# A change to a kernel

A Trainium2 kernel in raw Bass. Each change is traced through the code before it is run; then its result is given, and at the end why.

## The inputs

From the reference program:

~~~python
kernel_name = 'mk_adaln_d1_jaxref_r4_11f3d8'
~~~

The reference program's inputs, by name, type and shape:

~~~text
L0_attn_hidden_states: float32 [4, 1024, 512]
L0_attn_q_w: float32 [512, 512]
L0_attn_q_b: float32 [512]
L0_attn_k_w: float32 [32, 512]
L0_attn_k_b: float32 [32]
L0_attn_v_w: float32 [32, 512]
L0_attn_v_b: float32 [32]
L0_attn_o_w: float32 [512, 512]
L0_attn_o_b: float32 [512]
L0_ffn_SU_ug: float32 [512]
L0_ffn_SU_dp: float32 [2048]
L0_ffn_Wscale_ug: float32 [4096]
L0_ffn_Wscale_dp: float32 [512]
L0_ffn_W_up: float32 [2048, 512]
L0_ffn_W_gate: float32 [2048, 512]
L0_ffn_W_down: float32 [512, 2048]
L0_c: float32 [4, 512]
L0_wmod: float32 [512, 3072]
~~~

## The kernel

This version passes the check below. Parts that the changes do not touch are left out, as marked.

~~~python
import concourse.bass as bass
from concourse import mybir
from contextlib import ExitStack
F32 = mybir.dt.float32
F32R = mybir.dt.float32r
ALU = mybir.AluOpType
ACT = mybir.ActivationFunctionType
AX = mybir.AxisListType
P = 128
D = 512
KT = D // P
HEADS = 16
HD = D // HEADS
# ... lines 14 to 16 left out
HALF = 512
# ... lines 18 to 25 left out
NU = len(UNITS)
# ... lines 27 to 39 left out
FIRST_PART = {qt: i for i, parts in enumerate(SLOTS) for qt, k0, _, _ in parts if qt >= 4 and k0 == 0}
# ... lines 41 to 43 left out
NORM_ROWS = {(6, 1): 0, (6, 4): 1, (6, 7): 2, (7, 1): 3, (7, 4): 4, (7, 7): 5, (8, 2): 6, (8, 6): 7}
OUT_TILES = {5: {2: 0, 6: 1}, 6: {2: 2, 6: 3}, 7: {2: 4, 6: 5}, 8: {2: 6, 6: 7}}
ROWS = {(9, 4): (0, 0), (9, 8): (0, 1), (10, 4): (0, 2), (10, 8): (0, 3), (11, 2): (1, 0), (11, 4): (1, 1), (11, 8): (1, 2), (12, 4): (1, 3)}
# ... lines 47 to 59 stand in the diff
FOLD_RING = 4
BLOCK_IN, STAT_LEFT, NORM_LEFT, CROSS_LEFT, CAST_LEFT = 7, 6, 5, 2, 1
TURNS, HADS = [(4, 6), (3, 2), (3, 4), (3, 6)], [(1, 1), (1, 3), (1, 5), (1, 7)]
# ... lines 63 to 68 left out
def side_work(H, heads):
# ... lines 70 to 80 left out
        for place, key in enumerate([("max", 1, i) for i in range(NS)] + [("max", 2, i) for i in range(NS)]):
# ... lines 82 to 88 left out
    if H - n + HEADS < heads:
# ... lines 90 to 92 left out
        if n == KV_STEP:
            units[2].insert(0, ("kv", b + 1, 0))
            units[5].insert(0, ("kv", b + 1, 1))
            units[8].append(("v", b + 1))
    for kind in ("across", "along"):
        for i, (_, at, u) in enumerate(f for f in FOLDS if f[0] == kind):
            if at == left:
                ends[u].append((kind, i))
    for kind, where in (("turn", TURNS), ("had", HADS)):
        for k, (at, u) in enumerate(where):
            if at == left:
# ... lines 104 to 112 stand in the diff
    for H in range(B * HEADS):
        begin, units, ends = side_work(H, B * HEADS)
        order += begin + [key for u in range(NU) for key in units[u] + ends[u]]
    return {key: place for place, key in enumerate(order)}
class Chain:
    def __init__(self, engine, sem):
        self.engine, self.sem, self.base, self.n = engine, sem, 0, 0
    def link(self, instruction):
        self.n += 1
        instruction.then_inc(self.sem, 1)
        self.engine.wait_ge(self.sem, self.base + self.n)
def program(nc, io, B, S):
    TT = S // P
    assert S == 2 * HALF and TT == 8 and B > 1
    x1_dram = nc.dram_tensor("x1_dram", (B, TT, P, D), F32).ap()
    gains_dram = nc.dram_tensor("gains_dram", (2, B, D), F32).ap()
    inverse_dram = nc.dram_tensor("inverse_sums_dram", (4, S), F32).ap()
    qw_dram = nc.dram_tensor("qw_split_dram", (GROUPS, P, 2, KT, P), F32).ap()
# ... lines 131 to 134 left out
    with ctx:
        def sem(name):
            return ctx.enter_context(nc.semaphore(name))
        def place(stack, name, shape, dt=F32):
            return stack.enter_context(nc.sbuf_tensor(name, shape, dt))
        banks = ctx.enter_context(nc.psum_tensor("banks", [P, 8, HALF], F32))
        K = dict(
            ident=place(ctx, "ident", [P, P]), had=place(ctx, "hadamard", [P, P], F32R),
            mod=place(ctx, "mod", [P, 4, KT, B]), eps=place(ctx, "eps", [P, 1]), scratch=place(ctx, "scratch", [P, 1]),
            su=place(ctx, "signs", [P, KT + FT]), sug=place(ctx, "scale_upgate", [P, 2, FT]),
        )
        with ExitStack() as s:
            A = dict(
                ht=place(s, "h_t_split", [P, 2, KT, S], F32R), x=place(s, "x", [P, TT, D]),
                kvw=place(s, "kvw_split", [P, 2, KT, P], F32R), kv=place(s, "kv", [P, S]),
# ... lines 150 to 154 left out
                x1xr=place(s, "x1_and_residual", [P, 4, D]), ga=place(s, "gain_row", [P, D]),
# ... lines 156 to 158 left out
                sums=place(s, "sums", [P, 2, S // HD]), st6=place(s, "ln_stats", [P, TT, 6]), mv=place(s, "ln_mean_var", [P, TT, 2]),
                rs=place(s, "ln_rstd", [P, 3, TT]),
# ... lines 161 to 169 left out
        with ExitStack() as s:
            place(s, "under_q_split", [P, 2 * KT * S + TT * D + 2 * KT * P + S + 2 * S + 2 * KT * P + 2 * HALF + HALF])
            Z = dict(q_split=place(s, "q_weights_split", [P, 2, KT, D], F32R))
# ... lines 173 to 193 left out
def layer_norm_statistics(nc, dve, chain, T, b, t):
    dve.wait_ge(T["x_in"][t], 16 * (b + 1))
    tiles = len(T["x_in"])
    last = nc.vector.bn_stats(T["st6"][:, t, :], T["x"][:, t, :])
    if t == tiles - 1:
        chain.link(last)
        for n in range(tiles):
            last = nc.vector.bn_aggr(T["mv"][:, n, :], T["st6"][:, n, :])
        last.then_inc(T["stats_ready"], 1)
def layer_norm_deviations(nc, act, T, eps, b):
    act.wait_ge(T["stats_ready"], b + 1)
    nc.scalar.activation(T["rs"][:, 0, :], T["mv"][:, :, 1], ACT.Sqrt, bias=eps[:]).then_inc(T["sd_ready"], 1)
def layer_norm_inverses(nc, dve, chain, T, b):
    rs = T["rs"]
    dve.wait_ge(T["sd_ready"], b + 1)
    chain.link(nc.vector.reciprocal(rs[:, 1, :], rs[:, 0, :]))
    nc.vector.scalar_tensor_tensor(out=rs[:, 2, :], in0=T["mv"][:, :, 0], scalar=-1.0, in1=rs[:, 1, :],
                                   op0=ALU.mult, op1=ALU.mult).then_inc(T["rs_ready"], 1)
def layer_norm_rows(nc, act, T, b, t, done="xn_ready"):
    act.wait_ge(T["rs_ready"], b + 1)
    nc.scalar.activation(T["x"][:, t, :], T["x"][:, t, :], ACT.Identity, bias=T["rs"][:, 2, t:t + 1],
                         scale=T["rs"][:, 1, t:t + 1]).then_inc(T[done], 1)
def phase(nc, io, dram, B, S, sem, banks, K, A, W, Z, F):
    TT = S // P
    ALL = B * HEADS
    BLOCKS = B * S // HALF
    STEPS = BLOCKS * FT
    x1_dram, gains_dram, inverse_dram, qw_dram = dram["x1"], dram["gains"], dram["inverse"], dram["qw"]
# ... lines 222 to 228 stand in the diff
    ht, pr, qw, qb, qs, qst, kv, m1, nm, mr = (A[n] for n in ("ht", "pr", "qw", "qb", "qs", "qst", "kv", "m1", "nm", "mr"))
    oraw, sums, og4, ot, x1xr, masked_scores = (A[n] for n in ("oraw", "sums", "og4", "ot", "x1xr", "masked_scores"))
    x, x_in, xn_ready = T["x"], T["x_in"], T["xn_ready"]
    og, on = og4[:, 0:3, :], og4[:, 3, :]
    x1, xr = x1xr[:, 0:2, :], x1xr[:, 2:4, :]
# ... lines 234 to 236 left out
    up_bank, gate_bank, acc = banks[:, 0:2, :], banks[:, 2:4, :], banks[:, 4:8, :]
    def lent(buffer, first, k, n):
        return buffer[:, first:first + k * n].rearrange("p (k n) -> p k n", k=k)
# ... lines 240 to 258 stand in the diff
    ht_lo, kst_ready = sem("ht_lo"), sem("kst_ready")
    qw_in, q_hi = sem("qw_in"), sem("q_hi")
    q_loaded = [sem(f"q_loaded{n}") for n in range(4)]
    m_loaded = [sem(f"m_loaded{n}") for n in range(4)]
    side_full, side_free = ([sem(f"{name}{n}") for n in range(SLOTS_SIDE)] for name in ("side_full", "side_free"))
    nm_ready, scored, exped, masked = sem("nm_ready"), sem("scored"), sem("exped"), sem("masked")
    sums_inverted, inverse_out, inverse_in = sem("sums_inverted"), sem("inverse_out"), sem("inverse_in")
    pv_done, o_copied = sem("pv_done"), [sem("o_copied0"), sem("o_copied1")]
    gathered, group_taken = [sem("gathered0"), sem("gathered1")], sem("group_taken")
    group_scaled, group_hi, group_normed = sem("group_scaled"), sem("group_hi"), sem("group_normed")
    dve_step = sem("dve_step")
    small_in, had_ready = sem("ffn_small_in"), sem("had_ready")
    across_in, raw_in, again_in = sem("across_in"), [sem(f"raw_in{n}") for n in range(FOLD_RING)], [sem(f"again_in{n}") for n in range(FOLD_RING)]
    fold_hi, fold_out = sem("fold_hi"), [sem(f"fold_out{n}") for n in range(2)]
    fx1_in, stats2_ready, sd2_ready, xn2_ready = sem("x1_in"), sem("stats2_ready"), sem("sd2_ready"), sem("xn2_ready")
    turned, h2_ready, crossed, hb_hi, hb_lo = sem("turned"), sem("h2_ready"), sem("crossed"), sem("hb_hi"), sem("hb_lo")
    had_done, ht2_hi, ht2_lo = sem("had_done"), sem("ht2_hi"), sem("ht2_lo")
    ug_in, d_in = [sem(f"ug_in{n}") for n in range(UG_RING)], [sem(f"d_in{n}") for n in range(D_RING)]
    ug_cast, ug_ready, ug_done, silu_ready = sem("ug_cast"), sem("ug_ready"), sem("ug_done"), sem("silu_ready")
# ... lines 278 to 281 left out
        engine.wait_ge(side_free[r], len([place for place in places.values() if place % SLOTS_SIDE == r]))
# ... lines 283 to 287 left out
        r, use = slot(key)
        engine.wait_ge(side_free[r], use)
    def side_filled(engine, key):
        r, use = slot(key)
        engine.wait_ge(side_full[r], use)
        return r
    with nc.Block() as block:
        @block.sync
        def _(sp):
# ... lines 297 to 309 left out
            def gather(H):
# ... lines 311 to 318 left out
                for half in range(2):
                    sp.dma_start(og[j * HD:(j + 1) * HD, 2 * half, :], oraw[2 * half * HD:(2 * half + 1) * HD, H % 2, :]).then_inc(gathered[H % 2], 16)
            def spread_inverses(G):
                sp.wait_ge(sums_inverted, G + 1)
                sp.dma_start(inverse_dram.rearrange("j (t q) -> (j t) q", q=S // HD), sums[:, 0, :]).then_inc(inverse_out, 16)
# ... lines 324 to 328 left out
            def load_residual(b, t):
                if b * TT + t >= 2:
                    sp.wait_ge(x1_ready, b * TT + t - 1)
                sp.dma_start(xr[:, t % 2, :], io["x"][b, t]).then_inc(xr_in[t % 2], 16)
            def load_gains(b):
# ... lines 334 to 340 stand in the diff
                sp.dma_start(x1_dram[b, t], x1[:, t % 2, :]).then_inc(x1_out[t % 2], 16)
                if t + 2 < TT:
                    load_residual(b, t + 2)
            def load_rows(b, t):
                for k in range(KT):
                    side_taken(sp, ("rows", b - 1, 1, k))
                sp.dma_start(x[:, t, :], io["x"][b, t]).then_inc(x_in[t], 16)
            def load_block(blk):
# ... lines 349 to 351 left out
                if h == 0:
                    for n in range(2):
                        sp.wait_ge(x1_out[n], 16 * (b + 1) * TT // 2)
# ... lines 355 to 372 left out
            def network(g):
# ... lines 374 to 385 left out
                if g == FT - 1:
                    sp.wait_ge(x1_ready, B * TT)
                    sp.dma_start(gbw[:], gains_dram[1:2].to_broadcast([P, B, D])).then_inc(gbw_in, 16)
            def step(H):
# ... lines 390 to 400 left out
                    fetch_group(begin[0][1] + 1)
                if ALL - H == BLOCK_IN:
# ... lines 403 to 411 stand in the diff
                    load_residual(b - 1, 1)
                if b:
                    for t in OUT_TILES.get(n, {}).values():
                        store_tile(b - 1, t)
                if b == 0 and n < TT // 2 and B > 1:
                    for t in (2 * n, 2 * n + 1):
                        load_rows(1, t)
                if n >= KV_STEP and b + 2 < B:
                    for t in range(3 * (n - KV_STEP), min(TT, 3 * (n - KV_STEP) + 3)):
# ... lines 421 to 424 left out
                if left == AHEAD + 1:
                    for i in range(NS - SLOTS_SIDE, NS):
                        side_taken(sp, ("max", ALL - 1, i))
# ... lines 428 to 439 stand in the diff
                    sp.dma_start(kv_raw[:, :, r * HD:(r + 1) * HD], io["kwT"].rearrange("(k p) n -> p k n", p=P)).then_inc(kvw_in, 16)
                sp.dma_start(kv_raw[:, :, 96:P], io["vwT"].rearrange("(k p) n -> p k n", p=P)).then_inc(kvw_in, 16)
                sp.dma_start(qb[:], io["qb"][0]).then_inc(qw_in, 16)
                load_part(2)
                for r in range(3):
# ... lines 445 to 464 stand in the diff
                sp.wait_ge(qw_out, 16 * GROUPS)
                fetch_group(1)
# ... lines 467 to 488 left out
        def _(act):
            def modulate(key):
# ... lines 491 to 494 left out
                if i >= 2:
                    act.wait_ge(ht_lo, b * 2 * KT + i - 1)
                r = side_filled(act, key)
                nc.scalar.activation(kv[:, i % 2 * HALF:(i % 2 + 1) * HALF], side[:, r, :], ACT.Identity,
                                     bias=mod[:, 0, k, b:b + 1], scale=mod[:, 1, k, b:b + 1]).then_inc(side_free[r], 1)
            def keys_values(key):
# ... lines 501 to 506 stand in the diff
                r = side_filled(act, key)
                nc.scalar.activation(vs[:, key[1] % 2, :, 0:HD], side[:, r, 0:TT * HD].rearrange("p (t d) -> p t d", t=TT),
                                     ACT.Copy).then_inc(side_free[r], 1)
            def queries(key):
# ... lines 511 to 514 left out
                nc.scalar.activation(qs[:, 0, h * HALF:(h + 1) * HALF], side[:, r, :], ACT.Identity, bias=qb[:]).then_inc(q_hi, 1)
            def max_rows(key):
                r = side_filled(act, key)
                nc.scalar.activation(mr[:, key[1] % 2, :], side[0:16, r, 0:P], ACT.Copy).then_inc(side_free[r], 1)
            def load_fold(kind, i):
                if kind == "across":
                    if i == 0:
                        act.wait_ge(kst_ready, 2 * B)
                        act.dma_start(across[:], io["across"]).then_inc(across_in, 16)
                    act.dma_start(raw[:, i % FOLD_RING, :], io["w_down"].rearrange("(q j) n -> j q n", j=FT)[i]).then_inc(raw_in[i % FOLD_RING], 16)
# ... lines 525 to 556 left out
            def turn(nb, k, bank):
                b = nb // 2
                ins = nc.scalar.activation(hs[:, k, :], bank, ACT.Identity, bias=mod[:, 2, k, b:b + 1], scale=mod[:, 3, k, b:b + 1])
# ... lines 560 to 562 left out
            def deviations(nb):
# ... lines 564 to 599 left out
            def side_step(keys):
                for key in keys:
                    if key[0] == "rows":
                        modulate(key)
                    elif key[0] in ("across", "along"):
                        fold_halves(key)
                    elif key[0] == "turn":
                        r = side_filled(act, key)
                        turn(0, key[1], side[:, r, :]).then_inc(side_free[r], 1)
                    elif key[0] == "had":
                        if key[1] == 0:
                            for n in range(2):
                                act.wait_ge(fold_out[n], 16 * FT)
                        r = side_filled(act, key)
                        round_had(0, key[1], side[:, r, :])
                    elif key[0] == "kv":
                        keys_values(key)
                    elif key[0] == "v":
                        values(key)
                    elif key[0] == "q":
                        queries(key)
                    elif key[0] == "top":
                        max_rows(key)
            def evacuate(H, c):
# ... lines 624 to 626 left out
                nc.scalar.activation(oraw[:, H % 2, c * HALF:(c + 1) * HALF], obank[:, c, :], ACT.Copy).then_inc(o_copied[c], 1)
            def round_group(G, half):
                act.wait_ge(group_scaled, 2 * G + half + 1)
                at = slice(half * HALF, (half + 1) * HALF)
                nc.scalar.activation(ot[:, 0, G % GROUPS, at], on[:, at], ACT.Copy).then_inc(group_hi, 1)
            def step(H):
                b, n = divmod(H, HEADS)
                begin, units, ends = side_work(H, ALL)
                if n == ROOT_STEP and b + 1 < B:
                    layer_norm_deviations(nc, act, T, eps, b + 1)
                    nc.scalar.activation(scratch[:], eps[:], ACT.Exp)
# ... lines 638 to 640 left out
                side_step(begin)
                for u in range(NU):
                    at = H * NU + u
                    act.wait_ge(scored, at + 1)
# ... lines 645 to 652 stand in the diff
                    if u == PART_ENDS[1]:
                        evacuate(H, 0)
                    side_step(units[u])
                    if b + 1 < B:
                        if (n, u) in NORM_ROWS:
                            layer_norm_rows(nc, act, T, b + 1, NORM_ROWS[n, u])
# ... lines 659 to 662 left out
                    if (left, u) == (NORM_LEFT, 0):
                        deviations(0)
                    if left == CROSS_LEFT and u == 6:
# ... lines 666 to 696 stand in the diff
            evacuate(ALL - 1, 1)
            for g in range(STEPS):
                network(g)
        @block.gpsimd
        def _(pool):
            nc.gpsimd.memset(ident[:], 0.0).then_inc(const_step, 1)
# ... lines 703 to 705 left out
            pool.wait_ge(const_step, 4)
            nc.gpsimd.affine_select(out=ident[:], in_=ident[:], compare_op=ALU.not_equal, fill=1.0, base=0,
# ... lines 708 to 713 stand in the diff
                    for at in TRIANGLES[u]:
                        triangle = pr[:, u, at:at + P]
# ... lines 716 to 719 left out
        def _(dve):
            chain = Chain(dve, dve_step)
# ... lines 722 to 746 left out
            def split_queries(key):
                _, G, h = key
                dve.wait_ge(q_hi, 2 * G + h + 1)
                r, at = slot(key)[0], slice(h * HALF, (h + 1) * HALF)
                nc.vector.scalar_tensor_tensor(out=qs[:, 1, at], in0=side[:, r, :], scalar=qb[:], in1=qs[:, 0, at].bitcast(F32),
                                               op0=ALU.add, op1=ALU.subtract).then_inc(side_free[r], 1)
            def split_rows(key):
                _, b, h, k = key
                i, at = h * KT + k, slice(h * HALF, (h + 1) * HALF)
# ... lines 756 to 759 left out
            def stack_keys(b, h):
                at = slice(h * HALF, (h + 1) * HALF)
# ... lines 762 to 769 left out
            def add_halves(G, half):
                at = slice(half * HALF, (half + 1) * HALF)
# ... lines 772 to 775 left out
            def scale_group(G, half):
                at = slice(half * HALF, (half + 1) * HALF)
# ... lines 778 to 781 left out
            def split_group(G, half):
                at = slice(half * HALF, (half + 1) * HALF)
# ... lines 784 to 819 left out
                nc.vector.tensor_scalar(xn[:, t, :], fx1[nb % 2][:, t, :], F["mv"][:, t, 0:1], F["rs"][:, 1, t:t + 1],
                                        ALU.subtract, ALU.mult).then_inc(xn2_ready, 1)
# ... lines 822 to 835 left out
            def crossed_rest(nb, ks):
                dve.wait_ge(hb_hi, nb * KT + ks[-1] + 1)
                at = slice(ks[0], ks[-1] + 1)
# ... lines 839 to 918 left out
            def side_step(keys):
                for key in keys:
                    if key[0] == "rows":
                        split_rows(key)
                    elif key[0] == "q":
                        split_queries(key)
                    elif key[0] == "out":
                        project_tile(key)
                    elif key[0] == "along":
                        fold_rest(key)
                    elif key[0] == "shifts":
                        shifts(key)
                    elif key[0] == "had":
                        had_rest(0, key[1], side[:, slot(key)[0], :]).then_inc(side_free[slot(key)[0]], 1)
                    elif key[0] == "max":
                        reduce_slot(key)
                        if key[2] == NS - 1:
                            negate_maxima(key[1])
# ... lines 937 to 990 left out
            def split(hi, lo, raw):
                chain.link(nc.vector.tensor_copy(hi, raw))
                return nc.vector.tensor_tensor(lo, raw, hi.bitcast(F32), ALU.subtract)
            def shifts(key):
                r = side_filled(dve, key)
                for n in range(2):
                    last = nc.vector.scalar_tensor_tensor(out=mod[:, 2 + n], in0=side[:, r, n * KT * B:(n + 1) * KT * B].rearrange("p (k b) -> p k b", k=KT),
                                                          scalar=float(n), in1=su[:, 0:KT].unsqueeze(2).to_broadcast([P, KT, B]),
# ... lines 999 to 1037 stand in the diff
                chain.link(nc.vector.tensor_copy(ow[:, 0, k, :], ow_raw[:, k, :]))
                nc.vector.tensor_tensor(ow[:, 1, k, :], ow_raw[:, k, :], ow[:, 0, k, :].bitcast(F32), ALU.subtract)
            def projection_bias():
# ... lines 1041 to 1043 left out
                chain.link(nc.vector.tensor_copy(ob[2 * HD:2 * HD + 1, :], ob_raw[2 * HD:2 * HD + 1, :]))
                chain.link(nc.vector.tensor_tensor(ob[2 * HD:2 * HD + 1, :], ob_raw[2 * HD:2 * HD + 1, :],
                                                   ob[2 * HD:2 * HD + 1, :].bitcast(F32), ALU.subtract))
            def prepare(H, u):
                if (H, u) == (0, NU - 1):
                    dve.wait_ge(small_in, 80)
# ... lines 1050 to 1073 stand in the diff
                network(g)
            outputs(BLOCKS - 1)
        @block.tensor
        def _(pe):
# ... lines 1078 to 1082 left out
            def product(out, weights, moving, kts, last=True):
                for k in range(kts):
                    for a, m in ((0, 0), (0, 1), (1, 0)):
                        ins = nc.tensor.matmul(out, weights(a, k), moving(m, k), start=(k == 0 and a + m == 0),
                                               stop=(last and k == kts - 1 and a == 1))
                return ins
            def rows(key):
                _, b, h, k = key
# ... lines 1091 to 1106 stand in the diff
                product(side[:, r, :], lambda p, k: kvw[:, p, k, :],
                        lambda p, k: ht[:, p, k, h * HALF:(h + 1) * HALF], KT).then_inc(side_full[r], 1)
            def values(key):
                b = key[1]
                for h in range(2):
                    side_taken(pe, ("kv", b, h))
                r = side_slot(key)
                for t in range(TT):
                    last = nc.tensor.transpose(side[:, r, t * HD:(t + 1) * HD], kv[96:P, t * P:(t + 1) * P], ident[96:P, 96:P])
                last.then_inc(side_full[r], 1)
            def queries(key):
                _, G, h = key
                pe.wait_ge(qw_in, 32 * G + 16)
                if G == 0:
                    pe.wait_ge(q0_ready, 1)
                if G % GROUPS == 0:
                    pe.wait_ge(ht_lo, G // GROUPS * 2 * KT + (h + 1) * KT)
# ... lines 1124 to 1228 left out
            def side_step(keys):
                for key in keys:
                    if key[0] == "rows":
                        rows(key)
                    elif key[0] == "kv":
                        keys_values(key)
                    elif key[0] == "v":
                        values(key)
                    elif key[0] == "q":
                        queries(key)
                    elif key[0] == "max":
                        max_slot(key)
                    elif key[0] == "top":
                        max_top(key)
                    elif key[0] in ("across", "along"):
# ... lines 1244 to 1250 stand in the diff
                    elif key[0] == "had":
                        pe.wait_ge(hb_lo, key[1] + 1)
                        r = side_slot(key)
                        had_tile(0, key[1], side[:, r, :]).then_inc(side_full[r], 1)
                    else:
                        output(key)
            def score(H, u):
# ... lines 1258 to 1264 stand in the diff
                    pe.wait_ge(exped, at - SLOTS_SCORE + 1)
                for kt, q0, w, col in UNITS[u]:
                    last = nc.tensor.matmul(score_bank[:, at % SLOTS_SCORE, col:col + w], kst[0:98, b % 2, kt * P:(kt + 1) * P],
                                            qst[0:98, s, q0:q0 + w], start=True, stop=True)
                last.then_inc(scored, 1)
            def weigh(H, part):
                b = H // HEADS
                if part == 0:
                    pe.wait_ge(masked, H * len(TRIANGLES) + 3)
                    pe.wait_ge(exped, H * NU + PART_ENDS[0] + 1)
                    if H % HEADS == 0:
                        side_taken(pe, ("v", b))
                    for c in range(2):
# ... lines 1278 to 1284 stand in the diff
                for i, (half, u, kt, q0, w, col) in enumerate(WEIGHED[part]):
                    c = q0 // HALF
                    ends = c == part and (half, c) not in [(p[0], p[3] // HALF) for p in WEIGHED[part][i + 1:]]
                    last = nc.tensor.matmul(obank[half * 2 * HD:(half + 1) * 2 * HD, c, q0 - c * HALF:q0 - c * HALF + w],
# ... lines 1289 to 1329 stand in the diff
                    if u == (PART_ENDS[1] if H else FIRST_WEIGHED):
                        weigh(H, 0)
            weigh(ALL - 1, 1)
# ... lines 1333 to 1342 left out
def kernel(**inputs):
# ... lines 1344 to 1348 left out
    B, S, _ = x.shape
# ... lines 1350 to 1353 left out
    arrays = dict(
        x=lay(x.reshape(B, S // P, P, D)),
        cT=lay(a["c"].T.reshape(KT, P, B).transpose(1, 0, 2)),
        wmod=lay(a["wmod"]),
# ... lines 1358 to 1367 left out
    io = {k: nc.dram_tensor(f"in_{k}", v.shape, mybir.dt.from_np(v.dtype), kind="ExternalInput").ap() for k, v in arrays.items()}
    io["out"] = nc.dram_tensor("out", (B, S // P, P, D), F32, kind="ExternalOutput").ap()
# ... lines 1370 to 1372 left out
~~~

## The check

Each version is built for the chip and then run in the instruction-level simulator with its race detector on. The run must end, and the outputs must be finite and agree with the reference within bounds. A version can fail by a data race, a semaphore race, a deadlock, NaN or inf, wrong values, a read of memory that it has not written, or a refusal by the build. The simulator fills memory that was never written with NaN and refuses most reads of bytes that still belong to an earlier tile.

## Change 1, to the kernel above

~~~diff
--- before.py
+++ after.py
@@ -47,13 +47,13 @@
 KV_STEP = 13
 TOP_UNIT, FIRST_WEIGHED = 2, 6
 STACK_UNITS = (3, 7)
-PARTS = (0, 1, 2, 5, 3, 4)
-PART_BANK = {0: 0, 1: 1, 2: 2, 5: 0, 3: 6, 4: 7}
-BESIDE_MAXIMA = {("max", 0, 2 * k + 1): (5, k) for k in range(KT)}
-PART_BEHIND = {("kv", 0, 1): 2, ("top", 0): 3}
+FIRST_PARTS, LATER_PARTS = (0, 1), (2, 5, 3, 4)
+PART_ROWS = 32
+PART_BANKS = (6, 7)
+BESIDE_MAXIMA = {("max", 0, 2 * k + 1): k for k in range(KT)}
 FIRST_TOP_UNIT = 6
 SHIFTS_STEP, SHIFTS_UNIT = 1, 4
-FLOOR_STEPS, FLOORS = (2, 3), 5
+FLOOR_STEP, FLOORS = 2, 5
 PROJECTION_STEPS = (1, 5)
 FOLDS = [("across", left, u) for left, us in ((18, (4, 8)), (17, (4, 8)), (16, (4, 8)), (15, (2, 4, 6, 8)), (14, (4, 8)), (13, (4, 8)), (12, (4, 8))) for u in us]
 FOLDS += [("along", left, u) for left, us in ((10, (4, 8)), (9, (4, 8)), (8, (4, 8)), (7, (2, 4, 6, 8)), (6, (4, 8)), (5, (4, 8)), (4, (4, 8))) for u in us]
@@ -104,9 +104,8 @@
                 ends[u].append((kind, k))
     return begin, units, ends
 def side_before():
-    order = [("rows", 0, h, k) for h in range(2) for k in range(KT)]
-    order.insert(2 * KT - 1, ("q", 0, 0))
-    order += [("q", 0, 1), ("kv", 0, 0), ("kv", 0, 1)]
+    order = [("rows", 0, 0, k) for k in range(KT)] + [("rows", 0, 1, 0), ("rows", 0, 1, 1), ("q", 0, 0)]
+    order += [("rows", 0, 1, 2), ("rows", 0, 1, 3), ("kv", 0, 0), ("q", 0, 1), ("kv", 0, 1)]
     return order + [("max", 0, i) for i in range(NS)] + [("top", 0), ("v", 0)]
 def side_places(B):
     order = side_before()
@@ -222,7 +221,7 @@
     across_rows, down_rows = dram["across"], dram["down"]
     ident, had, mod, eps, scratch, su, sug = (K[n] for n in ("ident", "had", "mod", "eps", "scratch", "su", "sug"))
     T = dict(x=A["x"], st6=A["st6"], mv=A["mv"], rs=A["rs"], x_in=[sem(f"x_in{t}") for t in range(TT)],
-             stats_ready=sem("stats_ready"), sd_ready=sem("sd_ready"), rs_ready=sem("rs_ready"), xn_ready=sem("xn_ready"), first_xn=sem("first_xn"), first_last_xn=sem("first_last_xn"))
+             stats_ready=sem("stats_ready"), sd_ready=sem("sd_ready"), rs_ready=sem("rs_ready"), xn_ready=sem("xn_ready"), first_xn=sem("first_xn"))
     SLOTS_SCORE, SLOTS_SIDE = 3, 3
     score_bank, side, obank = banks[:, 0:3, :], banks[:, 3:6, :], banks[:, 6:8, :]
     ow, kvw, mask, kvb, ob, ones, kst, vs, ga = (A[n] for n in ("ow", "kvw", "mask", "kvb", "ob", "ones", "kst", "vs", "ga"))
@@ -240,19 +239,20 @@
     og_flat = og4[:].rearrange("p a s -> p (a s)")
     q_raw, q_split, ow_raw = x1xr[:], Z["q_split"], Z["ow_raw"]
     kv_raw = lent(masked_scores[:].rearrange("p a n -> p (a n)"), 0, KT, P)
-    wm = {0: lent(og_flat, 0, KT, D), 1: lent(og_flat, KT * D, KT, D), 2: Z["wm2"][:], 5: Z["wm5"][:],
-          3: lent(og_flat, 0, KT, D), 4: lent(og_flat, KT * D, KT, D)}
-    parts = {m: oraw[0:B, at, n * D:(n + 1) * D] for m, at, n in ((0, 0, 0), (1, 0, 1), (3, 1, 0), (4, 1, 1))}
-    parts.update({2: Z["gain_parts"][0:B, 0, :], 5: Z["gain_parts"][0:B, 1, :]})
-    gains, signs, sizes, wsd = Z["gains"][0:B], x1xr[0:B, 0, :], x1xr[0:B, 1, :], x1xr[0:B, 2, :]
+    wm_first = og_flat.rearrange("p (m k n) -> p m k n", m=2, k=KT)
+    wm = {0: wm_first[:, 0], 1: wm_first[:, 1], 2: Z["wm2"][:], 5: Z["wm5"][:], 3: wm_first[:, 0], 4: wm_first[:, 1]}
+    part_rows = (oraw[:, 0, 0:D], Z["gain_parts"][:, 0, :])
+    both = slice(0, PART_ROWS + B)
+    gains, signs, sizes, wsd = Z["gains"][both, 0, :], x1xr[both, 0, :], x1xr[both, 1, :], x1xr[PART_ROWS:PART_ROWS + B, 2, :]
     ob_raw, had_raw = ga[0:2 * HD + 1, :], x1xr[:, 3, 0:P]
-    ct, cs = lent(sums[:, 0, :], 0, KT, B), lent(sums[:, 1, :], 0, KT, B)
+    ct, cs = lent(sums[:, 0, :], 0, KT, B), lent(ga[:], 0, KT, PART_ROWS)
     shift_banks = banks[:, 7, 0:2 * KT * B].rearrange("p (m k b) -> p m k b", m=2, k=KT)
-    c_in, wm_in = sem("c_in"), {m: sem(f"wmod_in{m}") for m in range(6)}
+    c_in, wm_in, wm_first_in = sem("c_in"), {m: sem(f"wmod_in{m}") for m in LATER_PARTS}, [sem(f"wmod_first_in{k}") for k in range(KT)]
+    cs_clear, first_stats, first_sd, first_rs, first_pool_xn = sem("cs_clear"), sem("first_stats"), sem("first_sd"), sem("first_rs"), sem("first_pool_xn")
     kvw_in, qw_raw_in, ow_in, kvb_in, ob_in = sem("kvw_in"), sem("qw_raw_in"), sem("ow_in"), sem("kvb_in"), sem("ob_in")
     const_step, const_ready = sem("const_step"), sem("const_ready")
     silu_done, part_done, part_copied, gains_ready = sem("silu_c_done"), sem("part_done"), sem("part_copied"), sem("gains_ready")
-    shifts_done, mod_ready, kvw_hi, q0_hi = sem("shifts_done"), sem("mod_ready"), sem("kvw_hi"), sem("q0_hi")
+    shifts_done, mod_ready, kvw_hi, q0_hi, qw_hi = sem("shifts_done"), sem("mod_ready"), sem("kvw_hi"), sem("q0_hi"), sem("qw_hi")
     gains_out, kvw_ready, q0_ready, qw_split_ready, qw_out = sem("gains_out"), sem("kvw_ready"), sem("q0_ready"), sem("qw_split_ready"), sem("qw_out")
     x1_ready, xr_in, ga_in = sem("x1_ready"), [sem("xr_in0"), sem("xr_in1")], sem("ga_in")
     x1_out = [sem(f"x1_out{n}") for n in range(2)]
@@ -334,7 +334,7 @@
                 if b:
                     sp.wait_ge(x1_ready, b * TT)
                 else:
-                    sp.wait_ge(gains_out, 16)
+                    sp.wait_ge(gains_out, 32)
                 sp.dma_start(ga[:], gains_dram[0, b:b + 1].to_broadcast([P, D])).then_inc(ga_in, 16)
             def store_tile(b, t):
                 sp.wait_ge(x1_ready, b * TT + t + 1)
@@ -403,9 +403,10 @@
                     load_block(0)
                 if H:
                     gather(H - 1)
-                if H == FLOOR_STEPS[1] + 1:
+                if H == FLOOR_STEP + 1:
                     sp.wait_ge(gains_ready, 1)
-                    sp.dma_start(gains_dram.rearrange("g b n -> b g n"), gains).then_inc(gains_out, 16)
+                    for n in range(2):
+                        sp.dma_start(gains_dram[n], gains[n * PART_ROWS:n * PART_ROWS + B]).then_inc(gains_out, 16)
                 if b and n == 2:
                     load_gains(b - 1)
                     load_residual(b - 1, 0)
@@ -428,12 +429,15 @@
                     load_upgate(1)
             def begin():
                 wmv = io["wmod"].rearrange("(k p) (m n) -> m p k n", p=P, n=D)
+                wmk = io["wmod"].rearrange("(k p) (m n) -> k p m n", p=P, n=D)
                 def load_part(m):
                     sp.dma_start(wm[m], wmv[m]).then_inc(wm_in[m], 16)
                 sp.dma_start(ct, io["cT"]).then_inc(c_in, 16)
-                for m in (0, 1):
-                    load_part(m)
-                for t in range(TT):
+                for t in range(TT // 2):
+                    sp.dma_start(x[:, t, :], io["x"][0, t]).then_inc(x_in[t], 16)
+                for k in range(KT):
+                    sp.dma_start(wm_first[:, :, k, :], wmk[k, :, 0:len(FIRST_PARTS), :]).then_inc(wm_first_in[k], 16)
+                for t in range(TT // 2, TT):
                     sp.dma_start(x[:, t, :], io["x"][0, t]).then_inc(x_in[t], 16)
                 sp.dma_start(q_raw, io["qwT"].rearrange("(k p) n -> p k n", p=P)).then_inc(qw_raw_in, 16)
                 for r in range(3):
@@ -445,20 +449,21 @@
                     sp.dma_start(kvb[r * HD:(r + 1) * HD, :], io["kb"]).then_inc(kvb_in, 16)
                 sp.dma_start(kvb[96:P, :], io["vb"]).then_inc(kvb_in, 16)
                 load_part(5)
-                sp.wait_ge(part_done, 2)
+                sp.wait_ge(part_done, 1)
                 load_part(3)
+                load_part(4)
                 for h in range(2):
                     side_taken(sp, ("q", 0, h))
                 for H in range(3):
                     load_stack(H)
-                load_part(4)
-                sp.wait_ge(qw_split_ready, 1)
+                sp.wait_ge(qw_split_ready, KT)
                 for G in range(GROUPS):
                     sp.dma_start(qw_dram[G], q_split[:, :, :, G * P:(G + 1) * P].bitcast(F32)).then_inc(qw_out, 16)
                 load_max(0)
                 for to, of in ((had_raw, io["had"]), (su[:, 0:KT], io["su_ug"]), (su[:, KT:], io["su_dp"]), (sug[:], io["ws_ug"]),
                                (wsd, io["ws_dp"].to_broadcast([B, D]))):
                     sp.dma_start(to, of).then_inc(small_in, 16)
+                sp.wait_ge(part_done, 2)
                 for row in (0, 2 * HD):
                     sp.dma_start(ga[row:row + 1, :], io["ob"]).then_inc(ob_in, 16)
                 sp.dma_start(ow_raw[:], io["owT"].rearrange("(k p) n -> p k n", p=P)).then_inc(ow_in, 16)
@@ -501,6 +506,7 @@
                 h = key[2]
                 if h == 0 and key[1] == 0:
                     act.wait_ge(kvb_in, 64)
+                act.wait_ge(ht_lo, key[1] * 2 * KT + 2 * KT - 1 + h)
                 r = side_filled(act, key)
                 nc.scalar.activation(kv[:, h * HALF:(h + 1) * HALF], side[:, r, :], ACT.Identity, bias=kvb[:]).then_inc(side_free[r], 1)
             def values(key):
@@ -645,8 +651,6 @@
                     if H:
                         act.wait_ge(pv_done, (H - 1) * PARTS_OF_HEAD + (1 if u <= PART_ENDS[0] else 2))
                     nc.scalar.activation(pr[:, u, :], score_bank[:, at % SLOTS_SCORE, :], ACT.Exp, scale=SCALE).then_inc(exped, 1)
-                    if (H, u) == (0, KT):
-                        copy_part(4)
                     side_step(ends[u])
                     if u == PART_ENDS[0] and H:
                         evacuate(H - 1, 1)
@@ -666,31 +670,33 @@
                         round_crossed(0, range(KT))
                     if (left, u) == (CAST_LEFT, 5):
                         cast_upgate(0)
-            def copy_part(m):
-                act.wait_ge(part_done, PARTS.index(m) + 1)
-                nc.scalar.activation(parts[m], banks[0:B, PART_BANK[m], :], ACT.Copy).then_inc(part_copied, 1)
+            def copy_parts(n, rows):
+                act.wait_ge(part_done, n + 1)
+                nc.scalar.activation(part_rows[n][0:rows], banks[0:rows, PART_BANKS[n], :], ACT.Copy).then_inc(part_copied, 1)
+            def first_deviations(h, stats, done):
+                act.wait_ge(stats, 1)
+                at = slice(h * TT // 2, (h + 1) * TT // 2)
+                nc.scalar.activation(T["rs"][:, 0, at], T["mv"][:, at, 1], ACT.Sqrt, bias=eps[:]).then_inc(done, 1)
             act.wait_ge(c_in, 16)
-            nc.scalar.activation(cs, ct, ACT.Silu).then_inc(silu_done, 1)
-            copy_part(0)
-            layer_norm_deviations(nc, act, T, eps, 0)
-            copy_part(1)
-            for t in (TT - 2, TT - 1):
-                layer_norm_rows(nc, act, T, 0, t, "first_last_xn")
+            act.wait_ge(cs_clear, 1)
+            nc.scalar.activation(cs[:, :, 0:B], ct, ACT.Silu).then_inc(silu_done, 1)
+            first_deviations(0, first_stats, first_sd)
+            copy_parts(0, len(FIRST_PARTS) * PART_ROWS)
             act.wait_ge(mod_ready, 1)
             for key in side_before():
-                if key == ("top", 0):
-                    copy_part(5)
                 side_step([key])
-                if key == ("rows", 0, 0, 1):
+                if key == ("rows", 0, 0, 0):
+                    first_deviations(1, T["stats_ready"], T["sd_ready"])
+                if key == ("rows", 0, 0, 3):
                     act.wait_ge(qw_raw_in, 16)
                     nc.scalar.activation(qw[:, 0], q_raw[:, :, 0:P], ACT.Copy).then_inc(q0_hi, 1)
-                if key == ("rows", 0, 0, 3):
                     act.wait_ge(kvw_in, 64)
                     nc.scalar.activation(kvw[:, 0], kv_raw, ACT.Copy).then_inc(kvw_hi, 1)
                     nc.scalar.activation(scratch[:], eps[:], ACT.Exp)
                 if key == ("kv", 0, 1):
-                    copy_part(2)
-            copy_part(3)
+                    nc.scalar.activation(q_split[:, 0], q_raw, ACT.Copy).then_inc(qw_hi, 1)
+                if key == ("top", 0):
+                    copy_parts(1, len(LATER_PARTS) * PART_ROWS)
             act.wait_ge(qw_out, 16 * GROUPS)
             for H in range(ALL):
                 step(H)
@@ -708,6 +714,20 @@
                                     pattern=[[-1, P]], channel_multiplier=1).then_inc(const_ready, 1)
             nc.gpsimd.affine_select(out=mask[:, HALF - P:HALF], in_=mask[:, HALF - P:HALF], compare_op=ALU.is_ge, fill=-BIG,
                                     base=0, pattern=[[-1, P]], channel_multiplier=1).then_inc(const_ready, 1)
+            def first_rows(h, inverted):
+                pool.wait_ge(inverted, 1)
+                for t in (h * TT // 2 + 2, h * TT // 2 + 3):
+                    nc.gpsimd.tensor_scalar(x[:, t, :], x[:, t, :], T["mv"][:, t, 0:1], T["rs"][:, 1, t:t + 1],
+                                            ALU.subtract, ALU.mult).then_inc(first_pool_xn, 1)
+            first_rows(0, first_rs)
+            first_rows(1, T["rs_ready"])
+            pool.wait_ge(q0_hi, 1)
+            nc.gpsimd.tensor_tensor(qw[:, 1], q_raw[:, :, 0:P], qw[:, 0].bitcast(F32), ALU.subtract).then_inc(q0_ready, 1)
+            pool.wait_ge(kvw_hi, 1)
+            nc.gpsimd.tensor_tensor(kvw[:, 1], kv_raw, kvw[:, 0].bitcast(F32), ALU.subtract).then_inc(kvw_ready, 1)
+            pool.wait_ge(qw_hi, 1)
+            for k in range(KT):
+                nc.gpsimd.tensor_tensor(q_split[:, 1, k, :], q_raw[:, k, :], q_split[:, 0, k, :].bitcast(F32), ALU.subtract).then_inc(qw_split_ready, 1)
             for H in range(ALL):
                 for u in TRIANGLES:
                     pool.wait_ge(exped, H * NU + u + 1)
@@ -999,39 +1019,56 @@
                                                           op0=ALU.add, op1=ALU.mult)
                 last.then_inc(side_free[r], 1)
             def early():
+                nc.vector.memset(cs, 0.0).then_inc(cs_clear, 1)
                 nc.vector.memset(eps[:], EPS)
                 nc.vector.memset(obank[2 * HD:4 * HD, 0, 0:P], 0.0)
                 nc.vector.memset(kst[96:98, :, :].bitcast(F32), 1.0)
                 chain.link(nc.vector.memset(ones[:].bitcast(F32), 0.0))
                 for row in (0, 2 * HD):
                     nc.vector.memset(ones[row:row + 1, :].bitcast(F32), 1.0)
-                for t in range(TT):
-                    layer_norm_statistics(nc, dve, chain, T, 0, t)
-                layer_norm_inverses(nc, dve, chain, T, 0)
-                dve.wait_ge(T["rs_ready"], 1)
-                for t in range(TT - 2):
-                    if t == TT // 2:
-                        dve.wait_ge(shifts_done, 1)
-                        for n in range(2):
-                            last = nc.vector.tensor_scalar(mod[:, n], shift_banks[:, n], float(n), None, ALU.add)
-                        last.then_inc(mod_ready, 1)
+                first_statistics(0, range(TT // 2))
+                first_aggregates(0, first_stats)
+                first_inverses(0, first_sd, first_rs)
+                first_statistics(1, range(TT // 2, TT - 1))
+                dve.wait_ge(shifts_done, 1)
+                for n in range(2):
+                    last = nc.vector.tensor_scalar(mod[:, n], shift_banks[:, n], float(n), None, ALU.add)
+                last.then_inc(mod_ready, 1)
+                first_statistics(1, [TT - 1])
+                first_aggregates(1, T["stats_ready"])
+            def first_statistics(h, tiles):
+                for t in tiles:
+                    dve.wait_ge(x_in[t], 16)
+                    last = nc.vector.bn_stats(T["st6"][:, t, :], x[:, t, :])
+                if t % (TT // 2) == TT // 2 - 1:
+                    chain.link(last)
+            def first_aggregates(h, done):
+                for t in range(h * TT // 2, (h + 1) * TT // 2):
+                    last = nc.vector.bn_aggr(T["mv"][:, t, :], T["st6"][:, t, :])
+                last.then_inc(done, 1)
+            def first_inverses(h, deviations, done):
+                at = slice(h * TT // 2, (h + 1) * TT // 2)
+                dve.wait_ge(deviations, 1)
+                nc.vector.reciprocal(T["rs"][:, 1, at], T["rs"][:, 0, at]).then_inc(done, 1)
+                dve.wait_ge(done, 1)
+                for t in (h * TT // 2, h * TT // 2 + 1):
                     nc.vector.tensor_scalar(x[:, t, :], x[:, t, :], T["mv"][:, t, 0:1], T["rs"][:, 1, t:t + 1],
                                             ALU.subtract, ALU.mult).then_inc(T["first_xn"], 1)
-            def floor(n, stage):
-                g, out = Z["gain_parts"][0:B, n, :], gains[:, n, :]
-                if (n, stage) == (0, 0):
-                    dve.wait_ge(part_copied, PARTS.index(5) + 1)
+            def floor(stage):
+                g = part_rows[1][both]
+                if stage == 0:
+                    dve.wait_ge(part_copied, 2)
                     dve.wait_ge(small_in, 80)
-                if stage == 0:
                     chain.link(nc.vector.tensor_scalar(signs, g, 0.0, 2.0, ALU.is_ge, ALU.mult))
                 elif stage == 1:
                     chain.link(nc.vector.tensor_scalar(signs, signs, 1.0, None, ALU.subtract))
                 elif stage == 2:
                     chain.link(nc.vector.scalar_tensor_tensor(out=sizes, in0=g, scalar=-1.0, in1=g, op0=ALU.mult, op1=ALU.max))
                 elif stage == 3:
-                    chain.link(nc.vector.scalar_tensor_tensor(out=out, in0=sizes, scalar=0.25, in1=signs, op0=ALU.max, op1=ALU.mult))
-                elif n == 1:
-                    nc.vector.tensor_tensor(out, out, wsd, ALU.mult).then_inc(gains_ready, 1)
+                    chain.link(nc.vector.scalar_tensor_tensor(out=gains, in0=sizes, scalar=0.25, in1=signs, op0=ALU.max, op1=ALU.mult))
+                else:
+                    last_rows = gains[PART_ROWS:PART_ROWS + B]
+                    nc.vector.tensor_tensor(last_rows, last_rows, wsd, ALU.mult).then_inc(gains_ready, 1)
             def projection_weights(k):
                 if k == 0:
                     dve.wait_ge(ow_in, 16)
@@ -1050,24 +1087,16 @@
                     nc.vector.tensor_scalar(su[:, KT:], su[:, KT:], float(FF) ** -0.5, None, ALU.mult)
                     chain.link(nc.vector.tensor_scalar(su[:, 0:KT], su[:, 0:KT], float(D) ** -0.5, None, ALU.mult))
                     nc.vector.tensor_copy(had[:], had_raw).then_inc(had_ready, 1)
-                if H in FLOOR_STEPS and u < FLOORS:
-                    floor(FLOOR_STEPS.index(H), u)
+                if H == FLOOR_STEP and u < FLOORS:
+                    floor(u)
             early()
             before = side_before()
             for key in before:
+                side_step([key])
+                if key == ("rows", 0, 0, 0):
+                    first_inverses(1, T["sd_ready"], T["rs_ready"])
                 if key[0] == "kv":
                     stack_keys(key[1], key[2])
-                side_step([key])
-                if key == ("rows", 0, 0, 2):
-                    dve.wait_ge(q0_hi, 1)
-                    nc.vector.tensor_tensor(qw[:, 1], q_raw[:, :, 0:P], qw[:, 0].bitcast(F32), ALU.subtract).then_inc(q0_ready, 1)
-                if key == ("q", 0, 0):
-                    dve.wait_ge(kvw_hi, 1)
-                    nc.vector.tensor_tensor(kvw[:, 1], kv_raw, kvw[:, 0].bitcast(F32), ALU.subtract).then_inc(kvw_ready, 1)
-                if key == ("rows", 0, 1, KT - 1):
-                    chain.link(nc.vector.tensor_copy(q_split[:, 0], q_raw))
-                if key == ("q", 0, 1):
-                    nc.vector.tensor_tensor(q_split[:, 1], q_raw, q_split[:, 0].bitcast(F32), ALU.subtract).then_inc(qw_split_ready, 1)
             for H in range(ALL):
                 step(H)
             for g in range(STEPS):
@@ -1091,16 +1120,15 @@
                 if b:
                     pe.wait_ge(xn_ready, (b - 1) * TT + (h + 1) * TT // 2)
                 else:
-                    pe.wait_ge(T["first_xn"], TT - 2 if h else TT // 2)
-                    if h:
-                        pe.wait_ge(T["first_last_xn"], 2)
+                    pe.wait_ge(T["first_xn"], (h + 1) * TT // 4)
+                    pe.wait_ge(first_pool_xn, (h + 1) * TT // 4)
                 r = side_slot(key)
                 for t in range(TT // 2):
                     last = nc.tensor.transpose(side[:, r, t * P:(t + 1) * P], x[:, h * TT // 2 + t, k * P:(k + 1) * P], ident[:])
                 last.then_inc(side_full[r], 1)
             def keys_values(key):
                 _, b, h = key
-                pe.wait_ge(ht_lo, (b + 1) * 2 * KT)
+                pe.wait_ge(ht_lo, b * 2 * KT + (h + 1) * KT)
                 if b == 0:
                     pe.wait_ge(kvw_ready, 1)
                 r = side_slot(key)
@@ -1244,7 +1272,7 @@
                         fold_tile(key)
                     elif key[0] == "shifts":
                         r = side_slot(key)
-                        turned_parts((3, 4), side[:, r, :]).then_inc(side_full[r], 1)
+                        turned_parts(1, 2, side[:, r, :]).then_inc(side_full[r], 1)
                     elif key[0] == "turn":
                         r = side_slot(key)
                         turn(0, key[1], side[:, r, :]).then_inc(side_full[r], 1)
@@ -1258,7 +1286,7 @@
                 b, s = H // HEADS, H % 4
                 at = H * NU + u
                 if at == 0:
-                    pe.wait_ge(part_copied, PARTS.index(5) + 1)
+                    pe.wait_ge(part_copied, 2)
                 if u == 0:
                     pe.wait_ge(m_loaded[s], 16 * (H // 4 + 1))
                 if at >= SLOTS_SCORE:
@@ -1278,7 +1306,7 @@
                         if H:
                             pe.wait_ge(o_copied[c], H)
                         else:
-                            pe.wait_ge(part_copied, PARTS.index(3) + c + 1)
+                            pe.wait_ge(part_copied, c + 1)
                 else:
                     pe.wait_ge(masked, (H + 1) * len(TRIANGLES))
                 begun = {(half, 1) for half in range(2)} if part else set()
@@ -1289,41 +1317,42 @@
                                             vs[:, b % 2, kt, :], pr[:, u, col:col + w], start=(half, c) not in begun, stop=ends)
                     begun.add((half, c))
                 last.then_inc(pv_done, 1)
-            def part_product(m, k):
-                if k == 0:
-                    pe.wait_ge(wm_in[m], 16)
-                    if m == 5:
-                        pe.wait_ge(part_copied, 1)
-                ins = nc.tensor.matmul(banks[0:B, PART_BANK[m], :], cs[:, k, :], wm[m][:, k, :], start=(k == 0), stop=(k == KT - 1))
+            def part_products(n, ms, k):
+                for i, m in enumerate(ms):
+                    at = slice(i * PART_ROWS, (i + 1) * PART_ROWS)
+                    ins = nc.tensor.matmul(banks[at, PART_BANKS[n], :], cs[:, k, :], wm[m][:, k, :], start=(k == 0), stop=(k == KT - 1))
                 if k == KT - 1:
                     ins.then_inc(part_done, 1)
-            def turned_parts(ms, out):
-                for n, m in enumerate(ms):
-                    pe.wait_ge(part_copied, PARTS.index(m) + 1)
+            def turned_parts(n, first, out):
+                pe.wait_ge(part_copied, n + 1)
+                for i in range(2):
+                    at = slice((first + i) * PART_ROWS, (first + i) * PART_ROWS + B)
                     for k in range(KT):
-                        last = nc.tensor.transpose(out[:, (n * KT + k) * B:(n * KT + k + 1) * B], parts[m][:, k * P:(k + 1) * P], ident[0:B, 0:B])
+                        last = nc.tensor.transpose(out[:, (i * KT + k) * B:(i * KT + k + 1) * B], part_rows[n][at, k * P:(k + 1) * P], ident[at, at])
                 return last
             pe.wait_ge(silu_done, 1)
-            for m in (0, 1):
-                for k in range(KT):
-                    part_product(m, k)
+            for k in range(KT):
+                pe.wait_ge(wm_first_in[k], 16)
+                part_products(0, FIRST_PARTS, k)
             pe.wait_ge(const_ready, 2)
-            turned_parts((0, 1), banks[:, 7, :]).then_inc(shifts_done, 1)
-            for key in side_before():
+            before = side_before()
+            side_step(before[:1])
+            turned_parts(0, 0, banks[:, PART_BANKS[1], :]).then_inc(shifts_done, 1)
+            for key in before[1:]:
                 side_step([key])
                 if key in BESIDE_MAXIMA:
-                    part_product(*BESIDE_MAXIMA[key])
-                if key in PART_BEHIND:
-                    for k in range(KT):
-                        part_product(PART_BEHIND[key], k)
+                    k = BESIDE_MAXIMA[key]
+                    if k == 0:
+                        pe.wait_ge(mod_ready, 1)
+                        for m in LATER_PARTS:
+                            pe.wait_ge(wm_in[m], 16)
+                    part_products(1, LATER_PARTS, k)
             for H in range(ALL):
                 begin, units, ends = side_work(H, ALL)
                 side_step(begin)
                 for u in range(NU):
                     score(H, u)
                     side_step(units[u])
-                    if H == 0 and u < KT:
-                        part_product(4, u)
                     side_step(ends[u])
                     if u == PART_ENDS[0] and H:
                         weigh(H - 1, 1)
~~~

### Trace

1. Hunks in the diff's order.
 - Constants: `PARTS`/`PART_BANK` become `FIRST_PARTS`, `LATER_PARTS`, `PART_ROWS = 32`, `PART_BANKS = (6, 7)`; `FLOOR_STEP = 2`.
 - `side_before`: q(0,0) goes after rows(0,1,1), and kv(0,0) before q(0,1).
 - `T`: drops `first_last_xn`.
 - Views: `wm_first` over `og4`, `part_rows` over `oraw` and `gain_parts`, `cs` over `ga`, `gains`/`signs`/`sizes` on 32+B rows, `wsd` on rows 32 to 32+B. New semaphores.
 - SP: `gains_out` 32, two gain stores, new load order, `part_done` and `qw_split_ready` waits.
 - ACT: `keys_values` wait, `copy_parts`, `first_deviations`, `q_split` high half.
 - Pool: four x tiles, low halves of `qw`, `kvw`, `q_split`.
 - DVE: halved statistics, one 5-stage floor.
 - PE: `first_pool_xn`, `ht_lo` waits, `part_products`, `turned_parts`.

2. Is `cs` fully written before PE reads it? DVE does `memset(cs, 0.0).then_inc(cs_clear, 1)`. ACT waits for 1, writes `cs[:, :, 0:B]`, and increments `silu_done`, which PE awaits. The view is 4*32 = 128 floats of a 512-float row. The next writer of `ga` is the `ob` DMA, behind `sp.wait_ge(part_done, 2)`, so after the last read. Closed.

3. First products. For k=0..3, PE waits `wm_first_in[k]` 16 and writes bank 6 rows 0:32 and 32:64. The destination `wm_first[:, :, k, :]` is [128,2,512] and so is the source; `og_flat` has 4096 = 2*4*512 elements. Two groups are open in bank 6 at once. Does the second `start` at k=0 clear the first's bits? The Trainium skill's PSUM page says clearing is per bank and 32-partition quadrant, and each group has its own quadrant. M is 32, so rows B to 31 receive zeros from the cleared columns rather than stale data.

4. Does bank 6 still hold the zeros that DVE put at `obank[2 * HD:4 * HD, 0, 0:P]`, rows 64 to 127? First products touch only rows 0:64; turned parts and later products use bank 7. The zeros survive. The memset may be near the first products in time, but in other quadrants, which that page says may be accessed together. Closed.

5. Bank 7. `turned_parts(0, 0, ...)` writes it, DVE reads `shift_banks` and raises `mod_ready`. PE waits `mod_ready` 1 at k=0 of the later products. Four groups occupy rows 0, 32, 64, 96. `part_done` reaches 2 at k=3, ACT copies 128 written rows, and `part_copied` becomes 2. `weigh(0, 0)` waits `c + 1`: 1 for bank 6, 2 for bank 7. Closed.

6. Weight reloads. SP waits `part_done` 1, then loads parts 3 and 4 over parts 0 and 1. The matmul carrying the increment is the last of eight, and the TensorE page says matmuls complete in program order. Parts 2 and 5 have own buffers. The later products wait each `wm_in` at 16. `gather(0)` overwrites `og4` only after SP has passed `part_done` 2. Closed.

7. Is there a cycle at startup? PE runs `side_step(before[:1])`, needing `first_xn` 2 (DVE tiles 0,1) and `first_pool_xn` 2 (Pool tiles 2,3); both follow `first_rs`. ACT first does `first_deviations(0)`, then `copy_parts(0, 64)` after `part_done` 1. PE then turns parts; DVE, having finished statistics for tiles 4 to 6, waits `shifts_done` and gives `mod_ready`. DVE finishes tile 7 and raises `stats_ready`. ACT modulates key 0, then waits `stats_ready`; DVE splits key 0, then waits `sd_ready`. No cycle. For h=1 the waits are 4 and 4; two more tiles each are produced. `rs_ready`, `sd_ready` and `stats_ready` each end at 1, as batch 1 expects.

8. Statistics links. The call on `range(4, 7)` ends at t=6, 6%4=2, with no link; the call on `[7]` links. The aggregates therefore start after the last `bn_stats` has completed, and the earlier ones are ahead of it on a strict FIFO. Pool reads `mv` after `first_rs`, which follows ACT's wait on `first_stats`. Closed.

9. New order for `kv`. ACT's modulated rows pass through `kv` half i%2; i=6 uses half 0, i=7 half 1. kv(0,0) writes half 0 after `ht_lo` 7, kv(0,1) half 1 after 8: exactly the readers' counts. PE reads `ht` half 0 after 4 and half 1 after 8. For b=1 the values are 15, 16 and 12, 16. The body of `split_rows` is partly left out; its increment per key is implied by the existing i-1 wait. Closed on the printed part.

10. Pool's low halves. `qw[:, 1]` waits `q0_hi`, `kvw[:, 1]` waits `kvw_hi`, and `q_split[:, 1, k]` waits `qw_hi`. All operands are in SBUF, so the GpSimd ban on PSUM is not met. `kv_raw` aliases `masked_scores`: could DVE overwrite it while Pool reads? PE's kv(0,0) waits `kvw_ready` and the maxima follow it, so DVE's reads of max slots are behind it. SP waits `qw_split_ready` 4 = KT before storing and before loading `had_raw` and `wsd` into `q_raw`'s memory. PE q(0,0) waits `q0_ready`; Pool's chain before it needs only DVE's second inverses and ACT after rows(0,0,3). Closed.

11. SP's `part_done` 2 wait: PE reaches it beside ("max",0,7). The `load_stack(H)` calls are issued before the wait, so the maxima do not need SP after it, as far as the printed lines show (the body of `load_stack` is left out).

12. Floor. `both` covers 32+B rows, all written by `copy_parts(1, 128)`. Rows 0 to B are part 2, rows 32 on part 5. `last_rows` and `wsd` both start at partition 32, so no quadrant mismatch. `small_in` has five DMAs, 80. Two stores give `gains_out` 32, matching the wait. Readers of `gain_parts` rows 64 and 96 come at step 1. Its allocation is left out, so its partition count is not visible.

13. `turned_parts`: i=0 reads partitions 0 to B, i=1 partitions 32 to 32+B (64 and 96 for n=1), with `ident[at, at]`, a diagonal block and so an identity. Offsets i*KT+k give 2*KT*B columns. Could the two halves collide? The PSUM page warns that TensorE writes from different row tiles into one bank × quadrant raise `PSUM_COLLISION`; here small-K transposes from row tiles 0 and 32, then 64 and 96, go back to back into one bank with no wait between them. The bytes are disjoint and the issue is one queue. This stays open: it is a genuine hardware hazard, but the page places it in concurrent row-tile execution, and whether the simulator's detector models two writes of one engine is not shown.

14. Weighing: every semaphore count, alias and quadrant checked above closes. The riskiest new access for bytes is the interleaved product groups sharing a bank, closed by `at = slice(i * PART_ROWS, (i + 1) * PART_ROWS)`. The one remaining candidate is step 13's row-tile bank conflict, possible rather than certain. The forecast is a pass, with a bank conflict as the runner-up.

Verdict before the run: it passes the check (chance of passing: 74 in 100).

### Result

The version failed with a data race.

~~~text
PsumBankConflict: PSUM bank conflict (core 0): PE WRITE(banks) and the earlier PE WRITE(banks) both use PSUM bank 7, partitions 0-31, and nothing orders them: the earlier instruction is PE instruction #16 and engine PE is only synchronized with PE instructions through #8. PSUM collision: two Tensor Engine matmuls from different row tiles (stationary operands at SBUF partitions 0 and 32, tiling mode 32x128) write the same PSUM bank quadrant (partitions 0-127 and 0-127) without ordering. The PE array runs different row tiles of one tiling mode concurrently; on trn2 this is NRT error 1004 (PSUM_COLLISION) at 4 or more fp32 columns per matmul and silently wrong sums at 1-2 columns.
Prior Instruction I-11180 :  PE Matmult out=[dt.float32@banks_set+3596:[[4096, 128], [1, 4]]] in=[dt.float32@ident_set:[[128, 4], [1, 4]], dt.float32@o_raw_set+384:[[2048, 4], [1, 128]]] start_tensor_calc=True stop_tensor_calc=True is_transpose=True tile_size=(32, 128) tile_position=(0, 0) 
Current Instruction I-11181 :  PE Matmult out=[dt.float32@banks_set+3600:[[4096, 128], [1, 4]]] in=[dt.float32@ident_set+4128:[[128, 4], [1, 4]], dt.float32@o_raw_set+65536:[[2048, 4], [1, 128]]] start_tensor_calc=True stop_tensor_calc=True is_transpose=True tile_size=(32, 128) tile_position=(32, 0) 
~~~

## Why change 1 failed

Another version passed the same check. Against the failing version:

~~~diff
--- before.py
+++ after.py
@@ -252,7 +252,7 @@
     kvw_in, qw_raw_in, ow_in, kvb_in, ob_in = sem("kvw_in"), sem("qw_raw_in"), sem("ow_in"), sem("kvb_in"), sem("ob_in")
     const_step, const_ready = sem("const_step"), sem("const_ready")
     silu_done, part_done, part_copied, gains_ready = sem("silu_c_done"), sem("part_done"), sem("part_copied"), sem("gains_ready")
-    shifts_done, mod_ready, kvw_hi, q0_hi, qw_hi = sem("shifts_done"), sem("mod_ready"), sem("kvw_hi"), sem("q0_hi"), sem("qw_hi")
+    shifts_done, mod_ready, kvw_hi, q0_hi, qw_hi, part_turned = sem("shifts_done"), sem("mod_ready"), sem("kvw_hi"), sem("q0_hi"), sem("qw_hi"), sem("part_turned")
     gains_out, kvw_ready, q0_ready, qw_split_ready, qw_out = sem("gains_out"), sem("kvw_ready"), sem("q0_ready"), sem("qw_split_ready"), sem("qw_out")
     x1_ready, xr_in, ga_in = sem("x1_ready"), [sem("xr_in0"), sem("xr_in1")], sem("ga_in")
     x1_out = [sem(f"x1_out{n}") for n in range(2)]
@@ -405,8 +405,8 @@
                     gather(H - 1)
                 if H == FLOOR_STEP + 1:
                     sp.wait_ge(gains_ready, 1)
-                    for n in range(2):
-                        sp.dma_start(gains_dram[n], gains[n * PART_ROWS:n * PART_ROWS + B]).then_inc(gains_out, 16)
+                    for gain in range(2):
+                        sp.dma_start(gains_dram[gain], gains[gain * PART_ROWS:gain * PART_ROWS + B]).then_inc(gains_out, 16)
                 if b and n == 2:
                     load_gains(b - 1)
                     load_residual(b - 1, 0)
@@ -1329,6 +1329,9 @@
                     at = slice((first + i) * PART_ROWS, (first + i) * PART_ROWS + B)
                     for k in range(KT):
                         last = nc.tensor.transpose(out[:, (i * KT + k) * B:(i * KT + k + 1) * B], part_rows[n][at, k * P:(k + 1) * P], ident[at, at])
+                    if i == 0:
+                        last.then_inc(part_turned, 1)
+                        pe.wait_ge(part_turned, n + 1)
                 return last
             pe.wait_ge(silu_done, 1)
             for k in range(KT):
~~~

`turned_parts` takes its inputs from `part_rows[n][at, ...]` and `ident[at, at]`, where `at` starts at partition 0 for i=0 and at 32 for i=1. The start partition of the operands sets the row tile, so the four transposes of i=0 run at tile position (0, 0) and those of i=1 at (32, 0). Both write all 128 partitions of bank 7. In the message the i=0, k=3 transpose writes [1, 4] at element 3596 (bank 7 starts at 7*512 = 3584) and the i=1, k=0 one at 3600: adjacent columns, four each, so B is 4. Nothing waits between them.

The rule is that different row tiles may not write one bank × quadrant at the same time. The Trainium skill's PSUM page and the message both state it.

The repair's third hunk puts `last.then_inc(part_turned, 1)` and `pe.wait_ge(part_turned, n + 1)` after i=0; the first declares the semaphore. The second hunk repairs a separate fault that this message does not report: in SP's `step`, `for n in range(2)` overwrites the step number `n`, which the later tests in the same function still use. The increment sits on the last transpose of the first tile, and matmuls complete in order, so this cures the overlap, also for n=1, where the tiles are 64 and 96.

In the passing kernel every part lay at `0:B` and used `ident[0:B, 0:B]`, so one row tile served all. A chip would be harmed: that page measured error 1004 at 4 or more fp32 columns per matmul.

The trace in hindsight. Step 13 named the exact pair, bank and rule, and quoted no wait because there was none, yet left it open on "whether the simulator's detector models two writes of one engine is not shown". Step 14 then called it "possible rather than certain" and forecast a pass. The printed code decided it: `at` steps by `PART_ROWS`, the outputs span all 128 partitions, and the eight transposes are adjacent on one queue. The page's rule is by bank × quadrant, not by address, and it leaves the synchronization of different row tiles to software; the check runs with a race detector on.

Step 3 argued rightly for the products, whose `cs[:, k, :]` uses all 128 partitions, so one row tile, in separate quadrants; the turn reverses that, with small K and full output. Step 4's defence by quadrants concerns DVE against PE and does not carry over. Step 14's "riskiest new access", the interleaved product groups, was the safe one.

Steps 12 and 14 also missed a second fault. At H=3, `for n in range(2)` around the gain stores leaves `n` at 1, so `if b == 0 and n < TT // 2` reloads tiles 2 and 3 instead of loading tiles 6 and 7. On the printed lines `x_in[6]` and `x_in[7]` then stay at 16, while `layer_norm_statistics` for batch 1 waits for 32. Step 14's claim that every semaphore count closes was therefore false, and curing the bank conflict alone would have left a wait that nothing printed satisfies.

To carry over. When a change moves small-K matmul or transpose operands to start partitions 32, 64 or 96, list the row tiles that write each PSUM bank × quadrant; two different ones of one tiling mode need a semaphore wait or an explicit drain between them even on the one TensorE queue with disjoint columns.
